# A change to a kernel

A Trainium2 kernel in Tile for eight cores. Each change is traced through the code before it is run; then its result is given, and at the end why.

## The kernel

This version passes the check below. Lines that stand in the diff are not repeated here, as marked.

~~~python
from contextlib import ExitStack
import numpy as np
import ml_dtypes
import concourse.bass as bass
import concourse.tile as tile
from concourse import mybir
F32 = mybir.dt.float32
BF = mybir.dt.bfloat16
U16 = mybir.dt.uint16
U64 = mybir.dt.uint64
ALU = mybir.AluOpType
ACT = mybir.ActivationFunctionType
AX = mybir.AxisListType
P = 128
# ... lines 15 to 22 stand in the diff
def gather_sizes(n):
    sizes = []
    while n > 0:
        sizes.append(min(n, 1008))
        n -= sizes[-1]
    return sizes
def kernel(tc, ins, outs):
    nc = tc.nc
    out = outs[0]
    bf = ml_dtypes.bfloat16
    ident_d = nc.inline_tensor(np.eye(P).astype(bf), name="identc")
    gavg = np.kron(np.eye(32), np.full((4, 4), 0.25)).astype(np.float32)
    gavg_d = nc.inline_tensor(gavg, name="gavgc")
    cc = np.zeros((2, P, 8), np.float32)
    kk = np.arange(72) % 9
    for h in range(2):
        cc[h, :72, 0] = kk // 3 - 1.5 + 32 * h
        cc[h, :72, 1] = kk % 3 - 1.5
        cc[h, :, 2] = 1.0 if h == 1 else 0.0
        cc[h, :, 3] = 1.0 if h == 0 else 0.0
    cc_d = nc.inline_tensor(cc, name="corec")
    rc = np.zeros((P, 32 + 64), np.float32)
    rc[:, :32] = np.arange(32)
# ... lines 46 to 67 stand in the diff
        cons = cst.tile([P, 8], F32, name="cons")
        rowcol = cst.tile([P, 96], F32, name="rowcol")
        sv = cst.tile([P, 32], F32, name="sv")
# ... lines 71 to 76 stand in the diff
        fs = st.tile([P, 64, 64], BF, name="fs")
        qkvw = st.tile([P, 3, P], BF, name="qkvw")
        projw = st.tile([P, P], BF, name="projw")
        woffw = st.tile([P, 2 * P], BF, name="woffw")
        womw = st.tile([72, 3, P * 9], BF, name="womw")
# ... lines 82 to 119 stand in the diff
        nc.vector.tensor_copy(me[:, 0:1], mv[:, 0:1])
        nc.vector.scalar_tensor_tensor(me[:, 1:2], mv[:, 0:1], mv[:, 0:1], mv[:, 1:2], ALU.mult, ALU.add)
        gp = ps.tile([P, 2], F32, name="mm", tag="mm")
        nc.tensor.matmul(gp[:], gav[:], me[:], start=True, stop=True)
        gs = st.tile([P, 2], F32, name="gs")
        nc.vector.tensor_copy(gs[:], gp[:])
        ve = st.tile([P, 4], F32, name="ve")
        nc.vector.scalar_tensor_tensor(ve[:, 0:1], gs[:, 0:1], -1.0, gs[:, 0:1], ALU.mult, ALU.mult)
# ... lines 128 to 265 stand in the diff
                r0 = q0 // 64
                nc.vector.tensor_copy(F[:, 1 + r0:1 + r0 + Q // 64, 1:65], fp[:, 0:Q].rearrange("p (r w) -> p r w", w=64))
# ... lines 268 to 286 stand in the diff
                elif i == 1:
                    base = rowcol[0:72, 32:96].unsqueeze(1).to_broadcast([72, R, 64])
                if i < 2:
                    nc.vector.scalar_tensor_tensor(YX[:, i, 0:Q].rearrange("p (r w) -> p r w", w=64), omv, bomf[:, i:i + 1], base,
# ... lines 291 to 314 stand in the diff
                return w4[:, 0:Q, e].rearrange("p (c j) -> p j c", j=16)
            def pj(a):
                return a.rearrange("p (j c) -> p j c", j=16)
            w1 = wk.tile([72, 2, 512], F32, name="w1", tag="w1", bufs=1)
# ... lines 319 to 338 stand in the diff
                        continue
                    vk = v[:, 4 * (a - o):4 * (b - o)].rearrange("p (c j e) -> p e j c", j=16, e=4)
# ... lines 341 to 351 stand in the diff
                inc = cl.remote_dma_broadcast_einops(evq, yo[:, 0:Q], remote_sem=recv, repeat="R p f -> S p R f")
                cl.wait_inc(recv, inc, acquire=[evq])
            o2 = out.rearrange("b c h w -> c b (h w)")
# ... lines 355 to 365 stand in the diff
~~~

## The check

Each version is built for the chip and then run in the instruction-level simulator with its race detector on. The run must end, and the outputs must be finite and agree with the reference within bounds. A version can fail by a data race, a semaphore race, a deadlock, NaN or inf, wrong values, a read of memory that it has not written, or a refusal by the build. The simulator fills memory that was never written with NaN and refuses most reads of bytes that still belong to an earlier tile. Tile gives a tile its slot at its first write; tiles of one tag take their slots in the order in which the code first writes them, while other ready work may be reordered; a deadlock over slots is found when the kernel is built.

## Change 1, to the kernel above

~~~diff
--- before.py
+++ after.py
@@ -15,8 +15,11 @@
 N = 4096
 NT = 67
 MAGIC = 12582912.0
-CHUNK_ROWS = [8, 7, 7, 7, 3]
-L_ROWS = [7, 7, 7, 7, 4]
+CHUNK_ROWS = [4, 4, 4, 4, 4, 4, 4, 2, 1, 1]
+L_ROWS = [7, 8, 8, 4, 3, 2]
+GROUP = 1.85
+T_FIRST = 28.0
+SC = 32 ** -0.5
 def input_shard_spec():
     b = ("core_a", "core_b")
     return {"x": (b, None, None, None), "L1_conv_feat_s": (b, None, None, None)}
@@ -46,22 +49,25 @@
     rc[:, 32:] = np.arange(64)
     rc_d = nc.inline_tensor(rc, name="rowcolc")
     with ExitStack() as es:
+        es.enter_context(tc.manual_schedule(engines={mybir.EngineType.PE, mybir.EngineType.Activation, mybir.EngineType.DVE, mybir.EngineType.Pool}))
         cst = es.enter_context(tc.tile_pool(name="cst", bufs=1))
         ps = es.enter_context(tc.tile_pool(name="ps", bufs=1, space=bass.MemoryType.PSUM))
         pid = nc.sync.partition_id()
         half = nc.sync.snap(pid % 2)
-        KA = [cst.tile([P, N], BF, name=f"KA{t}") for t in range(2)]
-        QA = [cst.tile([P, 33 * 64], BF, name=f"QA{t}") for t in range(2)]
+        KA = cst.tile([P, N], BF, name="KA")
+        QA = cst.tile([P, 33 * 64], BF, name="QA")
         VT = cst.tile([P, 32, P], BF, name="VT")
-        T4 = cst.tile([P, NT * NT, 4], BF, name="T4")
         F = cst.tile([P, 34, 66], BF, name="F")
         FL = cst.tile([P, 33 * 64], BF, name="FL")
         xo = cst.tile([P, 33 * 64], BF, name="xo")
         fo = cst.tile([P, 33 * 64], BF, name="fo")
-        womT = cst.tile([P, 9, 3, 72], BF, name="womT")
+        T4 = cst.tile([P, NT * NT, 4], BF, name="T4")
+        womT = cst.tile([P, 3, 9, 72], BF, name="womT")
         wdcT = cst.tile([P, 9, P], BF, name="wdcT")
         woffT = cst.tile([P, 2, P], BF, name="woffT")
         wpT = cst.tile([P, P], BF, name="wpT")
+        wT0 = cst.tile([P, 3, P], BF, name="wT0")
+        wTs = cst.tile([P, 3, P], BF, name="wTs")
         ident = cst.tile([P, P], BF, name="ident")
         gav = cst.tile([P, P], F32, name="gav")
         ones = cst.tile([P, 32], BF, name="ones")
@@ -71,6 +77,9 @@
         bom = cst.tile([72, 3], BF, name="bom")
         bomf = cst.tile([72, 3], F32, name="bomf")
         vecs = cst.tile([P, 8], BF, name="vecs")
+        bbf = cst.tile([P, 2], BF, name="bbf")
+        wk = es.enter_context(tc.tile_pool(name="wk", bufs=2))
+        dr = es.enter_context(tc.tile_pool(name="dr", bufs=2, space=bass.MemoryType.DRAM))
         setup = ExitStack()
         st = setup.enter_context(tc.tile_pool(name="st", bufs=1))
         xb = st.tile([P, N], BF, name="xb")
@@ -82,38 +91,45 @@
         wdcw = st.tile([P, P * 9], BF, name="wdcw")
         x2 = ins["x"][0].rearrange("c h w -> c (h w)")
         f2 = ins["L1_conv_feat_s"][0].rearrange("c h w -> c (h w)")
+        def col(k):
+            return ins[k].rearrange("(p o) -> p o", o=1)
         for i in range(4):
             nc.sync.dma_start(out=xb[:, 1024 * i:1024 * (i + 1)], in_=x2[:, 1024 * i:1024 * (i + 1)])
         nc.scalar.dma_start(out=qkvw[:], in_=ins["L0_conv_qkv_w"].rearrange("(t o) c -> o t c", t=3))
         nc.scalar.dma_start(out=ident[:], in_=ident_d[:])
         nc.scalar.dma_start(out=gav[:], in_=gavg_d[:])
-        for i, k in enumerate(["L0_conv_norm_w", "L0_conv_norm_b", "L0_conv_proj_b", "L1_conv_b_dcn"]):
-            nc.scalar.dma_start(out=vecs[:, i:i + 1], in_=ins[k].rearrange("(p o) -> p o", o=1))
-        nc.scalar.dma_start(out=vecs[:, 4:7], in_=ins["L0_conv_qkv_b"].rearrange("(t p) -> p t", t=3))
-        nc.sync.dma_start(out=cons[:], in_=cc_d[bass.ds(half, 1), :, :].rearrange("o p f -> (o p) f"))
+        nc.gpsimd.dma_start(out=vecs[:, 0:1], in_=col("L0_conv_norm_w"))
+        nc.gpsimd.dma_start(out=vecs[:, 1:2], in_=col("L0_conv_norm_b"))
+        nc.gpsimd.dma_start(out=vecs[:, 4:7], in_=ins["L0_conv_qkv_b"].rearrange("(t p) -> p t", t=3))
         nc.sync.dma_start(out=xo[:, 0:2048], in_=x2[:, bass.ds(half * 2048, 2048)])
         nc.sync.dma_start(out=xo[:, 2048:2112], in_=x2[:, bass.ds((half * -64) + 2048, 64)])
-        nc.gpsimd.dma_start(out=fs[:], in_=f2.rearrange("c (h w) -> c h w", w=64))
+        nc.sync.dma_start(out=fs[:], in_=f2.rearrange("c (h w) -> c h w", w=64))
+        nc.sync.dma_start(out=cons[:], in_=cc_d[bass.ds(half, 1), :, :].rearrange("o p f -> (o p) f"))
         nc.sync.dma_start(out=fo[:, 0:2048], in_=f2[:, bass.ds(half * 2048, 2048)])
         nc.sync.dma_start(out=fo[:, 2048:2112], in_=f2[:, bass.ds((half * -64) + 2048, 64)])
-        nc.gpsimd.dma_start(out=projw[:], in_=ins["L0_conv_proj_w"][:, :])
-        nc.gpsimd.dma_start(out=woffw[:], in_=ins["L1_conv_W_off"].rearrange("o c a b -> o (c a b)"))
+        nc.sync.dma_start(out=vecs[:, 2:3], in_=col("L0_conv_proj_b"))
+        nc.sync.dma_start(out=projw[:], in_=ins["L0_conv_proj_w"][:, :])
+        nc.sync.dma_start(out=woffw[:], in_=ins["L1_conv_W_off"].rearrange("o c a b -> o (c a b)"))
         wom2 = ins["L1_conv_W_om"].rearrange("o c a b -> o (c a b)")
         yx = wom2[0:144, :].rearrange("(p two) f -> two p f", two=2)
-        nc.gpsimd.dma_start(out=womw[:, 0, :], in_=yx[0])
-        nc.gpsimd.dma_start(out=womw[:, 1, :], in_=yx[1])
-        nc.gpsimd.dma_start(out=womw[:, 2, :], in_=wom2[144:216, :])
+        nc.sync.dma_start(out=womw[:, 0, :], in_=yx[0])
+        nc.sync.dma_start(out=womw[:, 1, :], in_=yx[1])
+        nc.sync.dma_start(out=womw[:, 2, :], in_=wom2[144:216, :])
         bomr = ins["L1_conv_b_om"]
-        nc.gpsimd.dma_start(out=bom[:, 0:2], in_=bomr[0:144].rearrange("(p two) -> p two", two=2))
-        nc.gpsimd.dma_start(out=bom[:, 2:3], in_=bomr[144:216].rearrange("(p o) -> p o", o=1))
-        nc.gpsimd.dma_start(out=wdcw[:], in_=ins["L1_conv_W_dcn"].rearrange("o c a b -> o (c a b)"))
-        nc.gpsimd.dma_start(out=rowcol[:], in_=rc_d[:])
-        nc.gpsimd.memset(ones[:], 1.0)
-        nc.gpsimd.memset(F[:], 0.0)
-        nc.gpsimd.memset(T4[:], 0.0)
+        nc.sync.dma_start(out=bom[:, 0:2], in_=bomr[0:144].rearrange("(p two) -> p two", two=2))
+        nc.sync.dma_start(out=bom[:, 2:3], in_=bomr[144:216].rearrange("(p o) -> p o", o=1))
+        nc.sync.dma_start(out=wdcw[:], in_=ins["L1_conv_W_dcn"].rearrange("o c a b -> o (c a b)"))
+        nc.sync.dma_start(out=rowcol[:], in_=rc_d[:])
+        nc.sync.dma_start(out=vecs[:, 3:4], in_=col("L1_conv_b_dcn"))
+        nc.vector.memset(ones[:], 1.0)
+        nc.vector.memset(F[:].rearrange("p a b -> p (a b)").bitcast(F32), 0.0)
         stats = st.tile([P, 8, 6], F32, name="stats")
         for i in range(8):
             nc.vector.bn_stats(stats[:, i, :], xb[:, 512 * i:512 * (i + 1)])
+        for t in range(3):
+            tp = ps.tile([P, P], BF, name="tp", tag="mm")
+            nc.tensor.transpose(tp[:], qkvw[:, t, :], ident[:])
+            nc.scalar.copy(wT0[:, t, :], tp[:])
         mv = st.tile([P, 2], F32, name="mv")
         nc.vector.bn_aggr(mv[:], stats[:].rearrange("p a b -> p (a b)"))
         me = st.tile([P, 2], F32, name="me")
@@ -128,138 +144,154 @@
         nc.vector.tensor_scalar(ve[:, 1:2], ve[:, 0:1], gs[:, 1:2], 1e-5, ALU.add, ALU.add)
         nc.vector.memset(ve[:, 2:3], -0.5)
         nc.gpsimd.tensor_tensor(ve[:, 3:4], ve[:, 1:2], ve[:, 2:3], ALU.pow)
-        avec, bvec = sv[:, 0:1], sv[:, 1:2]
+        avec, bvec, qb, pb, bd = (sv[:, i:i + 1] for i in range(5))
         nc.vector.tensor_tensor(avec, ve[:, 3:4], vecs[:, 0:1], ALU.mult)
-        nc.vector.tensor_tensor(sv[:, 2:3], gs[:, 0:1], avec, ALU.mult)
-        nc.vector.tensor_tensor(bvec, vecs[:, 1:2], sv[:, 2:3], ALU.subtract)
-        bbf = cst.tile([P, 2], BF, name="bbf")
-        nc.vector.tensor_copy(bbf[:, 0:1], bvec)
-        wT0 = st.tile([P, 5, P], BF, name="wT0")
-        wTs = st.tile([P, 5, P], BF, name="wTs")
-        nc.vector.memset(wT0[:], 0.0)
-        for t in range(3):
-            tp = ps.tile([P, P], BF, name="tp", tag="mm")
-            nc.tensor.transpose(tp[:], qkvw[:, t, :], ident[:])
-            if t < 2:
-                dst = wT0[:, 2 * t:2 * t + 2, :].rearrange("p a (b c) -> p a b c", b=2)[:, :, :, 0:32]
-                nc.vector.tensor_copy(dst, tp[:].rearrange("p (a b c) -> p a b c", a=2, b=2))
-            else:
-                nc.vector.tensor_copy(wT0[:, 4, :], tp[:])
         nc.vector.tensor_scalar(wTs[:], wT0[:], avec, None, ALU.mult)
-        kb = st.tile([P, 1], F32, name="kb")
-        nc.vector.memset(kb[:], 0.0)
-        nc.vector.memset(kb[32:33, :], 1.0)
-        nc.vector.memset(kb[96:97, :], 1.0)
-        qbp = st.tile([P, 2], BF, name="qbp")
-        nc.vector.memset(qbp[:], 0.0)
-        for t in range(2):
+        nc.vector.tensor_tensor(sv[:, 8:9], gs[:, 0:1], avec, ALU.mult)
+        nc.vector.tensor_tensor(bbf[:, 0:1], vecs[:, 1:2], sv[:, 8:9], ALU.subtract)
+        bp = ps.tile([P, 1], F32, name="bp", tag="mm")
+        nc.tensor.matmul(bp[:], wT0[:, 0, :], bbf[:, 0:1], start=True, stop=True)
+        nc.vector.tensor_tensor(qb, bp[:], vecs[:, 4:5], ALU.add)
+        def sbig():
+            return ps.tile([P, 2, 512], F32, name="S", tag="S", bufs=3)
+        def qproj(c0, c1):
+            s = sbig()
+            nb = -(-(c1 - c0) // 512)
+            w = (c1 - c0) // nb
+            for j in range(nb):
+                nc.tensor.matmul(s[:, j, 0:w], wTs[:, 0, :], xo[:, c0 + w * j:c0 + w * (j + 1)], start=True, stop=True)
+            nc.vector.tensor_scalar(QA[:, c0:c1].rearrange("p (a b) -> p a b", a=nb), s[:, 0:nb, 0:w], qb, None, ALU.add)
+        def kproj(i):
+            s = sbig()
             for j in range(2):
-                h = 2 * t + j
-                nc.scalar.dma_start(out=qbp[64 * j:64 * j + 32, t:t + 1],
-                                    in_=ins["L0_conv_qkv_b"][32 * h:32 * h + 32].rearrange("(p o) -> p o", o=1))
-        qb = st.tile([P, 2], F32, name="qb")
-        for t in range(2):
-            bp = ps.tile([P, 1], F32, name="bp", tag="mm")
-            nc.tensor.matmul(bp[:], wT0[:, t, :], bbf[:, 0:1], start=True, stop=True)
-            nc.vector.tensor_tensor(qb[:, t:t + 1], bp[:], qbp[:, t:t + 1], ALU.add)
-        def sbig():
-            return ps.tile([P, 2, 512], F32, name="S", tag="S", bufs=2)
-        def evac(i, dst, src, bias):
-            if i % 2 == 0:
-                nc.vector.tensor_scalar(dst, src, bias, None, ALU.add)
-            else:
-                nc.scalar.activation(dst, src, ACT.Identity, bias=bias)
-        for t in range(2):
-            for c0, c1 in ((0, 1024), (1024, 2048), (2048, 2112)):
-                s = sbig()
-                w = min(512, c1 - c0)
-                nb = (c1 - c0) // w
-                for j in range(nb):
-                    nc.tensor.matmul(s[:, j, 0:w], wTs[:, t, :], xo[:, c0 + w * j:c0 + w * (j + 1)], start=True, stop=True)
-                evac(t, QA[t][:, c0:c1].rearrange("p (a b) -> p a b", a=nb), s[:, 0:nb, 0:w], qb[:, t:t + 1])
-        for i in range(4):
-            for t in range(2):
-                s = sbig()
-                for j in range(2):
-                    c0 = 1024 * i + 512 * j
-                    nc.tensor.matmul(s[:, j, :], wTs[:, 2 + t, :], xb[:, c0:c0 + 512], start=True, stop=True)
-                evac(t, KA[t][:, 1024 * i:1024 * (i + 1)].rearrange("p (a b) -> p a b", a=2), s[:], kb[:, 0:1])
+                c0 = 1024 * i + 512 * j
+                nc.tensor.matmul(s[:, j, :], wTs[:, 1, :], xb[:, c0:c0 + 512], start=True, stop=True)
+            nc.scalar.copy(KA[:, 1024 * i:1024 * (i + 1)].rearrange("p (a b) -> p a b", a=2), s[:])
+        def vproj(i):
             s = sbig()
             for j in range(8):
                 kt = 8 * i + j
-                nc.tensor.matmul(s[:, j // 4, 128 * (j % 4):128 * (j % 4 + 1)], xb[:, 128 * kt:128 * (kt + 1)], wTs[:, 4, :],
+                nc.tensor.matmul(s[:, j // 4, 128 * (j % 4):128 * (j % 4 + 1)], xb[:, 128 * kt:128 * (kt + 1)], wTs[:, 2, :],
                                  start=True, stop=True)
             nc.vector.tensor_copy(VT[:, 8 * i:8 * i + 8, :].rearrange("p (a b) c -> p a (b c)", a=2), s[:])
-        def tpose(dst, src, rows):
-            tp = ps.tile([P, P], BF, name="tp", tag="mm")
-            nc.tensor.transpose(tp[:, 0:rows], src, ident[0:rows, 0:rows])
-            nc.vector.tensor_copy(dst, tp[:, 0:rows])
-        tpose(wpT[:], projw[:], P)
-        tpose(woffT[:, 0, :], woffw[:, 0:P], P)
-        tp = ps.tile([P, P], BF, name="tp", tag="mm")
-        nc.tensor.transpose(tp[:], woffw[:, P:2 * P], ident[:])
-        nc.vector.tensor_scalar(woffT[:, 1, :], tp[:], 2.0, None, ALU.mult)
-        bvp = ps.tile([P, 1], F32, name="bp", tag="mm")
-        nc.tensor.matmul(bvp[:], wT0[:, 4, :], bbf[:, 0:1], start=True, stop=True)
-        nc.vector.tensor_tensor(bbf[:, 1:2], bvp[:], vecs[:, 6:7], ALU.add)
-        pbp = ps.tile([P, 1], F32, name="bp", tag="mm")
-        nc.tensor.matmul(pbp[:], wpT[:], bbf[:, 1:2], start=True, stop=True)
-        pb = sv[:, 3:4]
-        nc.vector.tensor_tensor(pb, pbp[:], vecs[:, 2:3], ALU.add)
-        bd = sv[:, 4:5]
-        nc.vector.tensor_copy(bd, vecs[:, 3:4])
-        nc.vector.tensor_copy(bomf[:], bom[:])
-        nc.vector.tensor_tensor(bomf[:, 0:2], bomf[:, 0:2], cons[0:72, 0:2], ALU.add)
-        nc.vector.tensor_scalar(bomf[:, 2:3], bomf[:, 2:3], 0.5, None, ALU.mult)
-        T4v = T4[:].rearrange("p (y x) e -> p y x e", x=NT)
-        for dy in range(2):
-            for dx in range(2):
-                nc.gpsimd.tensor_copy(T4v[:, 2 - dy:66 - dy, 2 - dx:66 - dx, 2 * dy + dx], fs[:])
-        for i in range(3):
-            wv = womw[:, i, :].rearrange("p (c k) -> p k c", k=9)
-            for k in range(9):
-                tpose(womT[:, k, i, :], wv[:, k, :], 72)
-        dv = wdcw[:].rearrange("p (c k) -> p k c", k=9)
-        for k in range(9):
-            tpose(wdcT[:, k, :], dv[:, k, :], P)
-        setup.close()
-        wk = es.enter_context(tc.tile_pool(name="wk", bufs=2))
-        dr = es.enter_context(tc.tile_pool(name="dr", bufs=2, space=bass.MemoryType.DRAM))
-        SC = 32 ** -0.5
-        def attention(q0, Q):
-            G = 512 // Q
-            G = 1 if G < 1 else G
-            G = 1 << (G.bit_length() - 1)
-            O = ps.tile([P, 512], F32, name="O", tag="O")
-            D = ps.tile([P, 512], F32, name="D", tag="D")
-            for g in range(32 // G):
-                for t in range(2):
-                    s = sbig()
-                    for i in range(G):
-                        kt = g * G + i
-                        for j in range(2):
-                            nc.tensor.matmul(s[:, j, i * Q:(i + 1) * Q], KA[t][64 * j:64 * j + 33, 128 * kt:128 * (kt + 1)],
-                                             QA[t][64 * j:64 * j + 33, q0:q0 + Q], start=True, stop=True)
-                    e = wk.tile([P, 2, 512], BF, name="E", tag="E", bufs=5)
-                    nc.scalar.activation(e[:, :, 0:G * Q], s[:, :, 0:G * Q], ACT.Exp, scale=SC)
-                    for i in range(G):
-                        kt = g * G + i
-                        for j in range(2):
-                            h = 2 * t + j
-                            nc.tensor.matmul(O[32 * h:32 * h + 32, 0:Q], VT[:, kt, 32 * h:32 * h + 32], e[:, j, i * Q:(i + 1) * Q],
-                                             start=(kt == 0), stop=(kt == 31), tile_position=(0, 32 * h))
-                        for j in range(2):
-                            h = 2 * t + j
-                            nc.tensor.matmul(D[32 * h:32 * h + 32, 0:Q], ones[:], e[:, j, i * Q:(i + 1) * Q],
-                                             start=(kt == 0), stop=(kt == 31), tile_position=(0, 32 * h))
-            rec = wk.tile([P, 512], F32, name="rec", tag="rec", bufs=1)
-            nc.vector.reciprocal(rec[:, 0:Q], D[:, 0:Q])
-            on = wk.tile([P, 512], BF, name="on", tag="on", bufs=1)
-            nc.vector.tensor_tensor(on[:, 0:Q], O[:, 0:Q], rec[:, 0:Q], ALU.mult)
-            pp = ps.tile([P, 512], F32, name="pp", tag="mm")
+        qproj(0, 256)
+        for i in range(4):
+            kproj(i)
+            vproj(i)
+        qproj(256, 1280)
+        qproj(1280, 2048)
+        qproj(2048, 2112)
+        def setup_small():
+            tp = ps.tile([P, 3, P], BF, name="tp", tag="mm")
+            nc.tensor.transpose(tp[:, 0, :], projw[:], ident[:])
+            nc.tensor.transpose(tp[:, 1, :], woffw[:, 0:P], ident[:])
+            nc.tensor.transpose(tp[:, 2, :], woffw[:, P:2 * P], ident[:])
+            nc.vector.tensor_copy(wpT[:], tp[:, 0, :])
+            nc.vector.tensor_copy(woffT[:, 0, :], tp[:, 1, :])
+            nc.vector.tensor_scalar(woffT[:, 1, :], tp[:, 2, :], 2.0, None, ALU.mult)
+            bvp = ps.tile([P, 1], F32, name="bp", tag="mm")
+            nc.tensor.matmul(bvp[:], wT0[:, 2, :], bbf[:, 0:1], start=True, stop=True)
+            nc.vector.tensor_tensor(bbf[:, 1:2], bvp[:], vecs[:, 6:7], ALU.add)
+            pbp = ps.tile([P, 1], F32, name="bp", tag="mm")
+            nc.tensor.matmul(pbp[:], wpT[:], bbf[:, 1:2], start=True, stop=True)
+            nc.vector.tensor_tensor(pb, pbp[:], vecs[:, 2:3], ALU.add)
+        def t4_fill():
+            T4v = T4[:].rearrange("p (y x) e -> p y x e", x=NT)
+            nc.gpsimd.memset(T4v[:, 0:3], 0.0)
+            nc.gpsimd.memset(T4v[:, 64:67], 0.0)
+            nc.gpsimd.memset(T4v[:, 3:64, 0:3, :], 0.0)
+            nc.gpsimd.memset(T4v[:, 3:64, 64:67, :], 0.0)
+            for dy in range(2):
+                for dx in range(2):
+                    nc.gpsimd.tensor_copy(T4v[:, 2 - dy:66 - dy, 2 - dx:66 - dx, 2 * dy + dx], fs[:])
+        def setup_layer1():
+            nc.vector.tensor_copy(bd, vecs[:, 3:4])
+            nc.vector.tensor_copy(bomf[:], bom[:])
+            nc.vector.tensor_tensor(bomf[:, 0:2], bomf[:, 0:2], cons[0:72, 0:2], ALU.add)
+            nc.vector.tensor_scalar(bomf[:, 2:3], bomf[:, 2:3], 0.5, None, ALU.mult)
+            yield ("acquire",)
+            for i in range(3):
+                wv = womw[:, i, :].rearrange("p (c k) -> p k c", k=9)
+                tp = ps.tile([P, 9, 72], BF, name="tp", tag="mm")
+                for k in range(9):
+                    nc.tensor.transpose(tp[:, k, :], wv[:, k, :], ident[0:72, 0:72])
+                    if k % 5 == 4:
+                        yield ("cost", 0.4, 0.0)
+                nc.vector.tensor_copy(womT[:, i, :, :], tp[:])
+                yield ("cost", 1.0, 1.0)
+            dv = wdcw[:].rearrange("p (c k) -> p k c", k=9)
+            for k0, k1 in ((0, 8), (8, 9)):
+                tp = ps.tile([P, 8, P], BF, name="tp", tag="mm")
+                for k in range(k0, k1):
+                    nc.tensor.transpose(tp[:, k - k0, :], dv[:, k, :], ident[:])
+                    if k % 4 == 3:
+                        yield ("cost", 0.4, 0.0)
+                nc.vector.tensor_copy(wdcT[:, k0:k1, :], tp[:, 0:k1 - k0, :])
+                yield ("cost", 1.0, 1.0)
+            yield ("release",)
+        t4_fill()
+        class Bg:
+            def __init__(self):
+                self.procs = []
+                self.locked = None
+            def add(self, gen, front=False):
+                self.procs.append([gen, 0.0, None])
+            def step(self, p, now):
+                try:
+                    r = next(p[0])
+                except StopIteration:
+                    self.procs.remove(p)
+                    return 0.0, 0.0
+                if r[0] == "cost":
+                    return r[1], r[2]
+                if r[0] == "until":
+                    p[1] = r[1]
+                elif r[0] == "acquire":
+                    if self.locked is None:
+                        self.locked = p
+                    else:
+                        p[2] = True
+                elif r[0] == "release":
+                    self.locked = None
+                    for o in self.procs:
+                        if o[2]:
+                            o[2] = None
+                            self.locked = o
+                            break
+                return 0.0, 0.0
+            def run(self, now, pe, dve):
+                for p in list(self.procs):
+                    while p in self.procs and pe > 0 and dve > 0 and p[2] is None and p[1] <= now:
+                        a, b = self.step(p, now)
+                        pe -= a
+                        dve -= b
+            def drain(self, now, limit=0):
+                while self.procs and (limit == 0 or fin[0] >= limit):
+                    ready = [p for p in self.procs if p[2] is None]
+                    p = min(ready, key=lambda q: q[1])
+                    now = max(now, p[1])
+                    clock[0] = now
+                    a, b = self.step(p, now)
+                    now += max(a, b)
+        bg = Bg()
+        fin = [0]
+        clock = [0.0]
+        pool_free = [T_FIRST + 25.0]
+        def finish_chunk(q0, Q, ods):
+            rec = wk.tile([P, 256], F32, name="rec", tag="rec", bufs=1)
+            nc.vector.tensor_copy(rec[0:64, 0:Q], ods[64:128, 1, 0:Q])
+            nc.vector.tensor_copy(rec[64:128, 0:Q], ods[0:64, 1, 0:Q])
+            nc.vector.reciprocal(rec[:, 0:Q], rec[:, 0:Q])
+            on = wk.tile([P, 256], BF, name="on", tag="on", bufs=5)
+            nc.vector.tensor_tensor(on[:, 0:Q], ods[:, 0, 0:Q], rec[:, 0:Q], ALU.mult)
+            yield ("cost", 0.0, 1.2)
+            yield ("until", clock[0] + 2.5)
+            yield ("acquire",)
+            pp = ps.tile([P, 256], F32, name="pp", tag="mm")
             nc.tensor.matmul(pp[:, 0:Q], wpT[:], on[:, 0:Q], start=True, stop=True)
             nc.vector.scalar_tensor_tensor(FL[:, q0:q0 + Q], pp[:, 0:Q], pb, xo[:, q0:q0 + Q], ALU.add, ALU.add)
-            fp = ps.tile([P, 512], F32, name="fp", tag="mm")
+            yield ("cost", 0.5, 0.4)
+            fp = ps.tile([P, 256], F32, name="fp", tag="mm")
             nc.tensor.matmul(fp[:, 0:Q], woffT[:, 0, :], FL[:, q0:q0 + Q], start=True, stop=False)
             nc.tensor.matmul(fp[:, 0:Q], woffT[:, 1, :], fo[:, q0:q0 + Q], start=False, stop=True)
             if q0 < 2048:
@@ -268,19 +300,55 @@
             else:
                 nc.vector.tensor_scalar(F[:, 0, 1:65], fp[:, 0:Q], cons[:, 2:3], None, ALU.mult)
                 nc.vector.tensor_scalar(F[:, 33, 1:65], fp[:, 0:Q], cons[:, 3:4], None, ALU.mult)
-        def layer1(r0, R):
+            yield ("cost", 0.5, 0.4)
+            yield ("release",)
+            fin[0] -= 1
+            rows_done(q0, Q)
+        def qk_exp(q0, Q, g):
+            G = 512 // Q
+            ss = [sbig(), sbig()]
+            for i in range(G):
+                kt = g * G + i
+                for h in range(4):
+                    nc.tensor.matmul(ss[h // 2][:, h % 2, i * Q:(i + 1) * Q], KA[32 * h:32 * h + 32, 128 * kt:128 * (kt + 1)],
+                                     QA[32 * h:32 * h + 32, q0:q0 + Q], start=True, stop=True)
+            es_ = []
+            for t in range(2):
+                e = wk.tile([P, 2, 512], BF, name="E", tag="E", bufs=6)
+                nc.scalar.activation(e[:], ss[t][:], ACT.Exp, scale=SC)
+                es_.append(e)
+            return es_
+        def pv(Q, g, es_, OD):
+            G = 512 // Q
+            for t in range(2):
+                for i in range(G):
+                    kt = g * G + i
+                    for j in range(2):
+                        h = 2 * t + j
+                        c = 32 * h
+                        nc.tensor.matmul(OD[c:c + 32, 0, 0:Q], VT[:, kt, c:c + 32], es_[t][:, j, i * Q:(i + 1) * Q],
+                                         start=(kt == 0 and t == 0), stop=(kt == 31 and t == 1), tile_position=(0, c))
+                    for j in range(2):
+                        h = 2 * t + j
+                        c = (32 * h + 64) % 128
+                        nc.tensor.matmul(OD[c:c + 32, 1, 0:Q], ones[:], es_[t][:, j, i * Q:(i + 1) * Q],
+                                         start=(kt == 0 and t == 0), stop=(kt == 31 and t == 1), tile_position=(0, c))
+        def layer1(r0, R, last):
             Q = 64 * R
             C = Q // 16
+            mc = 0.02 + Q / 1950.0
             YX = wk.tile([72, 2, 512], F32, name="YX", tag="YX", bufs=1)
             RR = wk.tile([72, 2, 512], F32, name="RR", tag="RR", bufs=1)
             LL = wk.tile([72, 2, 512], F32, name="LL", tag="LL", bufs=1)
             mk = wk.tile([72, 512], F32, name="mk", tag="mk", bufs=1)
+            yield ("acquire",)
             for i in range(3):
                 om = ps.tile([72, 512], F32, name="om", tag="mm")
                 for k in range(9):
                     ky, kx = k // 3, k % 3
-                    nc.tensor.matmul(om[:, 0:Q], womT[:, k, i, :], F[:, r0 + ky:r0 + ky + R, kx:kx + 64],
+                    nc.tensor.matmul(om[:, 0:Q], womT[:, i, k, :], F[:, r0 + ky:r0 + ky + R, kx:kx + 64],
                                      start=(k == 0), stop=(k == 8))
+                    yield ("cost", mc, 0.0)
                 omv = om[:, 0:Q].rearrange("p (r w) -> p r w", w=64)
                 if i == 0:
                     base = rowcol[0:72, r0:r0 + R].unsqueeze(2).to_broadcast([72, R, 64])
@@ -291,24 +359,28 @@
                                                    ALU.add, ALU.add)
                 else:
                     nc.scalar.activation(mk[:, 0:Q], om[:, 0:Q], ACT.Tanh, bias=bomf[:, 2:3], scale=0.5)
-            yx_, rr_, ll_ = YX[:, :, 0:Q], RR[:, :, 0:Q], LL[:, :, 0:Q]
-            nc.vector.tensor_scalar(yx_, yx_, -1.5, 63.5, ALU.max, ALU.min)
-            nc.vector.tensor_scalar(rr_, yx_, MAGIC, MAGIC, ALU.add, ALU.subtract)
-            nc.vector.tensor_tensor(ll_, yx_, rr_, ALU.subtract)
-            tt = wk.tile([72, 512], F32, name="tt", tag="tt", bufs=1)
+                if i == 1:
+                    yx_, rr_, ll_ = YX[:, :, 0:Q], RR[:, :, 0:Q], LL[:, :, 0:Q]
+                    nc.vector.tensor_scalar(yx_, yx_, -1.5, 63.5, ALU.max, ALU.min)
+                    nc.vector.tensor_scalar(rr_, yx_, MAGIC, MAGIC, ALU.add, ALU.subtract)
+                yield ("cost", 1.0, 1.0)
+            yield ("release",)
+            tt = LL[:, 0]
             nc.vector.scalar_tensor_tensor(tt[:, 0:Q], RR[:, 0, 0:Q], float(NT), RR[:, 1, 0:Q], ALU.mult, ALU.add)
             idx = wk.tile([72, 512], U16, name="idx", tag="idx", bufs=1)
             nc.vector.tensor_scalar(idx[:, 0:Q], tt[:, 0:Q], float(2 * NT + 2), None, ALU.add)
-            idd = dr.tile([72, 512], U16, name="idd", tag="idd")
-            nc.sync.dma_start(out=idd[:, 0:Q], in_=idx[:, 0:Q])
-            idw = wk.tile([P, 9 * 28], U16, name="idw", tag="idw")
-            idr = idd[:, 0:Q].rearrange("(g k) (j c) -> g j k c", k=9, j=16)
-            for g in range(8):
-                nc.sync.dma_start(out=idw[16 * g:16 * g + 16, 0:9 * C].rearrange("p (k c) -> p k c", k=9), in_=idr[g])
+            idw = wk.tile([P, 9 * 32], U16, name="idw", tag="idw")
+            idd = dr.tile([16, 72, C], U16, name="idd", tag="idd")
+            nc.sync.dma_start(out=idd[:].rearrange("j p c -> p j c"), in_=idx[:, 0:Q].rearrange("p (j c) -> p j c", j=16))
+            nc.sync.dma_start(out=idw[:, 0:9 * C], in_=idd[:].rearrange("j (g k) c -> g j (k c)", g=8))
+            pool_free[0] = max(pool_free[0], clock[0] + 7.0)
+            yield ("cost", 0.0, 1.0)
+            nc.vector.tensor_tensor(ll_, yx_, rr_, ALU.subtract)
             nc.vector.tensor_scalar(mk[:, 0:Q], mk[:, 0:Q], 0.5, 0.5, ALU.mult, ALU.add)
             m1 = wk.tile([72, 512], F32, name="m1", tag="m1", bufs=1)
             m0 = wk.tile([72, 512], F32, name="m0", tag="m0", bufs=1)
             nc.vector.scalar_tensor_tensor(m1[:, 0:Q], LL[:, 0, 0:Q], 0.5, mk[:, 0:Q], ALU.add, ALU.mult)
+            yield ("cost", 0.0, 1.0)
             nc.vector.tensor_tensor(m0[:, 0:Q], mk[:, 0:Q], m1[:, 0:Q], ALU.subtract)
             w4 = wk.tile([72, 512, 4], BF, name="w4", tag="w4", bufs=1)
             def wv(e):
@@ -319,20 +391,41 @@
             for e, m in ((1, m1), (0, m0)):
                 nc.vector.scalar_tensor_tensor(w1[:, e, 0:Q], LL[:, 1, 0:Q], 0.5, m[:, 0:Q], ALU.add, ALU.mult)
                 nc.vector.tensor_copy(wv(2 * e + 1), pj(w1[:, e, 0:Q]))
+                yield ("cost", 0.0, 1.0)
                 nc.vector.tensor_tensor(wv(2 * e), pj(m[:, 0:Q]), pj(w1[:, e, 0:Q]), ALU.subtract)
             wd = dr.tile([8, 9, 4 * Q], BF, name="wd", tag="wd")
             nc.sync.dma_start(out=wd[:].rearrange("g k f -> (g k) f"), in_=w4[:, 0:Q, :].rearrange("p q e -> p (q e)"))
-            dc = ps.tile([P, 512], F32, name="dc", tag="dc")
             idf = idw[:, 0:9 * C]
             wdf = wd[:].rearrange("g k f -> g (k f)")
-            o = 0
-            for n in gather_sizes(9 * Q):
-                wb = wk.tile([P, 1008 * 4], BF, name="wb", tag="wb", bufs=3)
+            sizes = gather_sizes(9 * Q)
+            offs = [sum(sizes[:i]) for i in range(len(sizes))]
+            vs, wbs, done_at = [], [], []
+            def fetch(i):
+                o, n = offs[i], sizes[i]
+                wb = big.tile([P, 1008 * 4], BF, name="wb", tag="wb", bufs=3)
                 nc.sync.dma_start(out=wb[:, 0:4 * n], in_=wdf[:, 4 * o:4 * (o + n)].unsqueeze(1).to_broadcast([8, 16, 4 * n]))
-                v = wk.tile([P, 1008 * 4], BF, name="v", tag="v", bufs=3)
+                wbs.append(wb)
+                v = big.tile([P, 1008 * 4], BF, name="v", tag="v", bufs=5)
                 nc.gpsimd.indirect_copy(v[:, 0:4 * n].bitcast(U64), T4[:].rearrange("p n e -> p (n e)").bitcast(U64),
                                         idf[:, o // 16:(o + n) // 16], i_know_this_is_slow=True)
-                nc.vector.tensor_tensor(v[:, 0:4 * n], v[:, 0:4 * n], wb[:, 0:4 * n], ALU.mult)
+                vs.append(v)
+                pool_free[0] = max(pool_free[0], clock[0]) + 6.4
+                done_at.append(pool_free[0])
+            def mults():
+                nxt = min(3, len(sizes))
+                for i in range(nxt):
+                    fetch(i)
+                for i, n in enumerate(sizes):
+                    yield ("until", done_at[i] + 3.0)
+                    nc.vector.tensor_tensor(vs[i][:, 0:4 * n], vs[i][:, 0:4 * n], wbs[i][:, 0:4 * n], ALU.mult)
+                    if nxt < len(sizes):
+                        fetch(nxt)
+                        nxt += 1
+                    yield ("cost", 0.0, 2.0)
+                    if last:
+                        yield ("seg", i)
+            def taps(i, dc):
+                o, n, v = offs[i], sizes[i], vs[i]
                 for k in range(9):
                     a, b = max(o, k * Q), min(o + n, (k + 1) * Q)
                     if a >= b:
@@ -341,11 +434,28 @@
                     dk = dc[:, 0:Q].rearrange("p (j c) -> p j c", j=16)[:, :, (a - k * Q) // 16:(b - k * Q) // 16]
                     for e in range(4):
                         nc.tensor.matmul(dk, wdcT[:, k, :], vk[:, e], start=(k == 0 and e == 0), stop=(k == 8 and e == 3))
-                o += n
+                        yield ("cost", 0.02 + (b - a) / 1950.0, 0.0)
+            dc = None
+            for r in mults():
+                if r[0] == "seg":
+                    if dc is None:
+                        yield ("acquire",)
+                        dc = ps.tile([P, 512], F32, name="dc", tag="mm")
+                    yield from taps(r[1], dc)
+                else:
+                    yield r
+            if dc is None:
+                yield ("acquire",)
+                yield ("until", clock[0] + 2.5)
+                dc = ps.tile([P, 512], F32, name="dc", tag="mm")
+                for i in range(len(sizes)):
+                    yield from taps(i, dc)
             yo = wk.tile([P, 512], BF, name="yo", tag="yo")
             nc.vector.tensor_scalar(yo[:, 0:Q], dc[:, 0:Q], bd, 0.0, ALU.add, ALU.max)
             nc.vector.tensor_tensor(yo[:, 0:Q], yo[:, 0:Q], FL[:, 64 * r0:64 * r0 + Q], ALU.add)
-            ev = wk.tile([P, 8, 512], BF, name="ev", tag="ev", bufs=1)
+            yield ("cost", 1.0, 1.0)
+            yield ("release",)
+            ev = big.tile([P, 8, 512], BF, name="ev", tag="ev", bufs=1)
             evq = ev[:].rearrange("p r q -> p (r q)")[:, 0:8 * Q].rearrange("p (r q) -> p r q", r=8)
             with tc.collective(replica_groups=[list(range(8))], shared_outs=[evq], sems=1) as cl:
                 (recv,) = cl.sems
@@ -355,11 +465,52 @@
             for h in range(2):
                 p0 = 2048 * h + 64 * r0
                 nc.sync.dma_start(out=o2[:, :, p0:p0 + Q], in_=evq.rearrange("p (b h) q -> p h b q", h=2)[:, h])
-        rows = [sum(CHUNK_ROWS[:i]) for i in range(6)]
-        lr = [sum(L_ROWS[:i]) for i in range(6)]
-        attention(0, 64 * CHUNK_ROWS[0])
-        attention(2048, 64)
-        for i in range(5):
-            if i + 1 < 5:
-                attention(64 * rows[i + 1], 64 * CHUNK_ROWS[i + 1])
-            layer1(lr[i], L_ROWS[i])
+        rows = [sum(CHUNK_ROWS[:i]) for i in range(len(CHUNK_ROWS))]
+        lr = [sum(L_ROWS[:i]) for i in range(len(L_ROWS))]
+        chunks = [(64 * r, 64 * n) for r, n in zip(rows, CHUNK_ROWS)]
+        chunks.insert(1, (2048, 64))
+        done = [0, 0]
+        big = None
+        def rows_done(q0, Q):
+            nonlocal big
+            if q0 < 2048:
+                done[0] += Q // 64
+            while done[1] < len(L_ROWS) and (lr[done[1]] + L_ROWS[done[1]] + 1 <= done[0] or done[0] == 32):
+                if big is None:
+                    setup.close()
+                    big = es.enter_context(tc.tile_pool(name="big", bufs=2))
+                i = done[1]
+                bg.add(layer1(lr[i], L_ROWS[i], i >= len(L_ROWS) - 2))
+                done[1] += 1
+        def flush(p):
+            q0, Q, g, es_, OD = p
+            if g == 0:
+                OD[0] = ps.tile([P, 2, 256], F32, name="OD", tag="OD")
+            pv(Q, g, es_, OD[0])
+            if g == 32 // (512 // Q) - 1:
+                bg.drain(clock[0], 3)
+                fin[0] += 1
+                ods = wk.tile([P, 2, 256], F32, name="ods", tag="ods", bufs=4)
+                nc.vector.tensor_copy(ods[:, :, 0:Q], OD[0][:, :, 0:Q])
+                if q0 == 0:
+                    setup_small()
+                    bg.add(finish_chunk(q0, Q, ods))
+                    bg.add(setup_layer1())
+                else:
+                    bg.add(finish_chunk(q0, Q, ods))
+        LAG = 2
+        n = 0
+        pend = []
+        for q0, Q in chunks:
+            OD = [None]
+            for g in range(32 // (512 // Q)):
+                es_ = qk_exp(q0, Q, g)
+                pend.append((q0, Q, g, es_, OD))
+                if len(pend) > LAG:
+                    flush(pend.pop(0))
+                clock[0] = T_FIRST + GROUP * n
+                bg.run(clock[0], 0.6, 1.6)
+                n += 1
+        for p in pend:
+            flush(p)
+        bg.drain(clock[0] + GROUP)
~~~

### Trace

1. Hunks in diff order.
- Constants: ten chunks, six layer-1 blocks, timing constants, `SC`.
- Pools: `manual_schedule` over PE, Activation, DVE and Pool. One `KA`/`QA` replaces two. `wT0` and `wTs` move to `cst`; `wk` and `dr` open before `st`.
- Loads: many DMAs move from Pool to SP.
- Projections: no zero padding and no K bias row. `S` gets bufs=3.
- `t4_fill` writes borders and interior; `Bg` interleaves generators at build time.
- Attention: `OD` holds O and D in one bank. `ods`, `on` and `E` get new buffer counts.
- `layer1` becomes a generator, `idd` is relaid, and `wb`, `v`, `ev` move to `big`. `dc` takes tag `mm`.
- Driver: lag of two groups, `flush`, `rows_done`.

2. PSUM. `S` is [P,2,512] F32, two banks times three, so 6. `OD` is 2×256×4 = 2048 bytes, 1 bank. `mm` is 1. Total 8. The largest `mm` tiles are `[P, 8, P]` BF and `[P, 512]` F32, 2048 bytes each. It fits exactly.

3. SBUF, in bytes per partition padded to 32.
- `cst`: KA 8192, QA 4224, VT 8192, F 4512, FL+xo+fo 12672, T4 35936, womT 3904, wdcT 2304, woffT+wpT 768, wT0+wTs 1536, ident+gav 768, and small tiles 736. Sum 83744.
- `wk`: rec 1024, on 2560, E 12288, ods 8192, YX/RR/LL 12288, mk 2048, idx 1024, idw 1152, m0/m1 4096, w4 4096, w1 4096, yo 2048. Sum 54912.
- `big`: wb 24192, v 40320, ev 8192. Sum 72704.

Total 211360. The Trainium skill's SBUF page gives about 208 KiB usable, so about 1,500 bytes remain. `st` is about 27 KB and is closed before `big` opens.

4. Do two accumulations in the `OD` bank destroy each other? For t=0, kt=0, heads 0 and 1 start O in quadrants 0 and 1, and D goes to `(32 * h + 64) % 128`, quadrants 2 and 3, also with start. Each quadrant gets exactly one start, its first matmul of the chunk. For t=1, O of heads 2 and 3 lands in quadrants 2 and 3 without start, and D in 0 and 1 at columns 256 and up. The PSUM page says a start clears the whole bank in its quadrant, so those first writes meet clear bits and overwrite. Columns are disjoint. The stop at kt=31, t=1 is the last write of every quadrant. At Q=64, G=8, only i=0 of g=0 has kt=0, so the same holds.

5. Is the denominator on the right rows? Head 0's D is at 64 and `rec[0:64]` copies `ods[64:128, 1]`; head 2's D is at 0 and goes to `rec[64:128]`. The heads match.

6. Row tiles in `qk_exp`: head h writes `ss[h // 2][:, h % 2]`, so four row tiles go to four banks. A slot passes to another head only after its Exp has read it. Operands start at 0, 32, 64 and 96, which the TensorE page lists as legal. A builder rule on deriving position 96 is not visible.

7. Dropping the K bias: a constant added to k adds a term that depends only on the query, and softmax removes it. Q keeps `qb`, from `bp` plus `vecs[:, 4:5]`. The old temporary in column 2 is now column 8, so `qb` is not overwritten.

8. T4: memsets cover rows 0–2 and 64–66, and columns 0–2 and 64–66 of rows 3–63. The dy=0 copy covers rows 2–65, dy=1 rows 1–64, with columns likewise. Cells in 3–63 × 3–63 are written for all four e. Nothing stays unwritten.

9. `idd`: index q = j·C + c is stored at [j, p, c]. The read "j (g k) c -> g j (k c)" gives partition 16g+j, column k·C+c, the old layout. C is at most 32, and `idw` has 9·32 columns. `tt` aliases `LL[:, 0]`; `idx` reads it before `ll_` is written.

10. E slots: with LAG=2, three groups are pending, six tiles, bufs=6. `flush` emits the oldest reads before the next `qk_exp`. `OD` is rewritten only after the `ods` copy. `drain(clock[0], 3)` brings `fin` below 3, so at most three chunks are outstanding, against `ods` bufs=4 and `on` bufs=5.

11. Is tag `mm`, one slot, ever opened by two generators? Every use after setup lies between "acquire" and "release"; `setup_small` runs while `bg` is empty. On release the lock goes to the first waiter in list order. `setup_layer1` is added before later finishers, so its reads of `womw` and `wdcw` are emitted before the finisher that reaches 8 rows calls `setup.close()`.

12. Halo: blocks end at 7, 15, 23, 27, 30, 32 and need 8, 16, 24, 28, 31 rows, or 32 for the last. Rows done go 4, 8, 12, …, 28, 30, 31, 32. The 2048 chunk is second, so F rows 0 and 33 precede block 0.

13. Can block i+1 write `YX` or `w4` before block i's reads are emitted? After release, block i yields only costs until its first "until" in `mults`; `run` serves it first, and `drain` breaks the tie at 0.0 by list order. All reads of the single-slot tiles come first.

14. Slots of `v`, bufs=5: gather counts are 4, 5, 5, 3, 2, 2. Block 1's second gather needs a slot that block 0's taps free. A cycle would need DVE to sit at a multiply for that gather while those taps stand on PE behind work needing later DVE. Block 0's taps are due about 2.5 after its last multiply and lock. Block 1's first multiply is due 6.4 later at least, and uses the fifth, free slot; its second is due 12.8 later. While taps run they empty the PE budget (about 0.25 each against 0.6), so block 1 stands still.

15. At the end, new blocks have time 0.0 in `drain`, and their gathers can be emitted before block 2's taps. Block 2's taps then carry about its last gather plus 5.5, against block 3's first multiply at plus 9.4, so the taps come first. A long wait for the lock could reverse this; hand estimates show none, but they are not exact.

16. Taps: with Q=512 the first segment covers k=0 in full, so start at k=0, e=0 clears once; later splits such as 4032–4096 accumulate. Q=192 and Q=128 have k=0 whole as well.

17. DMAs moved to SP load bf16 tiles, apart from `rowcol`, which is F32 like `rc_d`. Plain loads of x and feat on SP already suit; the dtype of the remaining weights is not shown.

18. Weighing: values, banks, space and halo order close. The riskiest new access is the gather into `v` across blocks, a possible deadlock, held off by `yield ("until", done_at[i] + 3.0)` and the earlier taps. No certain fault was found; the forecast is a pass, with a slot deadlock as the main alternative.

Verdict before the run: it passes the check (chance of passing: 75 in 100).

### Result

The version passed the check.

## Why change 1 passed

A near version deadlocked:

~~~text
concourse.bass_interp.DeadlockException: Deadlock detected!
Tile on_5824 (needed by I-5825, InstTensorTensor from kernel.py::286) is waiting for a slot of tag 'on' (without tag= or offset=, a tile's tag is its name) of pool 'wk' (bufs=2); all of that tag's slots are held by on_5472, on_5478.
Tile pp_5882 (needed by I-5883, InstMatmult from kernel.py::291) is waiting for a slot of tag 'mm' of pool 'ps' (bufs=1); all of that tag's slots are held by dc_5583.
If the tiles on a line above must be live at the same time, raise bufs= for their tag or give some of them another tag.
[cut]
~~~

From that version to this one:

~~~diff
--- before.py
+++ after.py
@@ -283,5 +283,5 @@
             nc.vector.tensor_copy(rec[64:128, 0:Q], ods[0:64, 1, 0:Q])
             nc.vector.reciprocal(rec[:, 0:Q], rec[:, 0:Q])
-            on = wk.tile([P, 256], BF, name="on", tag="on", bufs=2)
+            on = wk.tile([P, 256], BF, name="on", tag="on", bufs=5)
             nc.vector.tensor_tensor(on[:, 0:Q], ods[:, 0, 0:Q], rec[:, 0:Q], ALU.mult)
             yield ("cost", 0.0, 1.2)
@@ -366,5 +366,5 @@
                 yield ("cost", 1.0, 1.0)
             yield ("release",)
-            tt = wk.tile([72, 512], F32, name="tt", tag="tt", bufs=1)
+            tt = LL[:, 0]
             nc.vector.scalar_tensor_tensor(tt[:, 0:Q], RR[:, 0, 0:Q], float(NT), RR[:, 1, 0:Q], ALU.mult, ALU.add)
             idx = wk.tile([72, 512], U16, name="idx", tag="idx", bufs=1)
@@ -491,5 +491,5 @@
                 bg.drain(clock[0], 3)
                 fin[0] += 1
-                ods = wk.tile([P, 2, 256], F32, name="ods", tag="ods", bufs=3)
+                ods = wk.tile([P, 2, 256], F32, name="ods", tag="ods", bufs=4)
                 nc.vector.tensor_copy(ods[:, :, 0:Q], OD[0][:, :, 0:Q])
                 if q0 == 0:
~~~

The weakest place is `on`. In `finish_chunk` DVE writes it, and then `yield ("until", clock[0] + 2.5)` and `yield ("acquire",)` can hold back its only reader, the `pp` matmul, while a `layer1` block keeps the lock and the single `mm` slot as `dc`. Meanwhile other finishers can write further `on` tiles. `tc.manual_schedule` names PE, Activation, DVE and Pool, and the order on each of these is taken to be the emission order of the code.

Three can be live at once: `bg.drain(clock[0], 3)` leaves `fin[0]` at 2 or less, and `fin[0] += 1` makes it 3. `bufs=5` covers them. Three `ods` slots would cover them too, so the fourth is not what the message asks for. The alias of `tt` saves 2048 bytes; without it the sum would be 213408, above the usable space of about 208 KiB.

With `bufs=2` the message shows the cycle. `on_5824` waits for a slot held by `on_5472` and `on_5478`; `pp_5882` waits for `mm`, held by `dc_5583`. The older `on` slots are freed by their `pp` matmuls, which need `mm`. `dc` is freed when DVE reads it into `yo`. Since `dc_5583` is still held while DVE waits at the write of `on_5824`, an in-order DVE must have that read behind the blocked write. The message names the tiles; which `pp` belongs to which `on` is inferred.

The deciding rule, from the code and the message: a tag needs as many slots as tiles written before the first one's reader can be issued, when that reader waits for work that the writing in-order engine has behind those writes and all those tiles must be live at the same time. The earlier kernel managed with `bufs=1` because `attention` emitted `on` and its `pp` back to back. Nothing of the near version reaches a chip.

The trace in hindsight. The forecast was right. Step 10 decided it: "at most three chunks are outstanding, against `ods` bufs=4 and `on` bufs=5". The recount agrees: `fin[0]` at most 2 before the increment, 3 after. Step 11 supplied the lock on `mm` but did not join it to `on`, so step 18 named the gather into `v` as the riskiest access, while the near version broke at `on`.

The space sum recounts to 211360 bytes, leaving about 1,500.

The pass settles, for the simulator, the doubt about `v` slots in steps 14 and 15, the position 96 in step 6 and the unseen dtypes in step 17. Steps 6 and 17 rested on unseen rules or lines, and step 15 on inexact time estimates.

To carry over. When a change defers the reader of a tile behind a build-time lock, count how many tiles of that tag can be written before the lock frees, and compare that with `bufs`, following the in-order engine that must also release the lock holder's slot.
